# A change to a kernel

A Trainium2 kernel in raw Bass. Each change is traced through the code before it is run; then its result is given, and at the end why.

## The inputs

From the reference program:

~~~python
kernel_name = 'mk_hybrid_d1_jaxref_r8_99d317'
~~~

The reference program's inputs, by name, type and shape:

~~~text
L0_attn_a_x: float32 [16, 512, 128]
L0_attn_a_qkv_w: float32 [128, 384]
L0_attn_a_qkv_b: float32 [384]
L0_attn_a_out_w: float32 [128, 128]
L0_attn_a_out_b: float32 [128]
L0_attn_b_W_in: float32 [512, 128]
L0_attn_b_W_x: float32 [40, 256]
L0_attn_b_W_dt: float32 [256, 8]
L0_attn_b_b_dt: float32 [256]
L0_attn_b_A_log: float32 [256, 16]
L0_attn_b_W_bc: float32 [32, 256]
L0_attn_b_W_zy: float32 [256, 256]
L0_attn_b_W_mix: float32 [256, 256]
L0_attn_b_D: float32 [256]
L0_attn_b_ln_gamma: float32 [256]
L0_attn_b_ln_beta: float32 [256]
L0_attn_b_W_out: float32 [128, 256]
L0_ffn_router_w: float32 [8, 128]
L0_ffn_gate_w: float32 [8, 128, 256]
L0_ffn_gate_b: float32 [8, 256]
L0_ffn_up_w: float32 [8, 128, 256]
L0_ffn_up_b: float32 [8, 256]
L0_ffn_down_w: float32 [8, 256, 128]
L0_ffn_down_b: float32 [8, 128]
~~~

## The kernel

This version passes the check below. Parts that the changes do not touch are left out, as marked.

~~~python
from contextlib import ExitStack
import numpy as np
import concourse.bass as bass
from concourse import mybir
P = 128
F32 = mybir.dt.float32
BF16 = mybir.dt.bfloat16
U32 = mybir.dt.uint32
ALU = mybir.AluOpType
ACT = mybir.ActivationFunctionType
AX = mybir.AxisListType.X
B, T, DM = 16, 512, 128
TB = T // P
NH, HD = 16, 8
HG = 4
SCALE = HD ** -0.5
PARTS = 3
SLOTS = PARTS * PARTS
QR = SLOTS * HD
BIAS = 96
K_SLOTS = ((5, 7), (1, 8), (2, 4))
# ... lines 22 to 24 left out
DI, NS, DR = 256, 16, 8
DB = DI // P
GC = 8
NG = DI // GC
NR = 32 // GC
ITERS, STEP, EPS = 8, 0.99, 1e-5
TH = T // 2
# ... lines 32 to 43 stand in the diff
    def __init__(self, seq, section, turn=0):
        self.seq, self.section, self.turn = seq, section, turn
class Signal:
    def __init__(self, sem, before, turn, behind, unit=1):
        self.sem, self.n, self.unit = sem, (before, turn, behind), unit
        self.seen = [0, 0, 0]
        self.total = before + ITERS * turn + behind
    def up(self, at):
        self.seen[at.section] += 1
        return self.unit
    def count(self, at, k):
        before, turn, _ = self.n
        skipped = (0, before, before + ITERS * turn)[at.section]
        value = at.seq * (self.total * self.unit) + (skipped + k) * self.unit
        return value + at.turn * (turn * self.unit) if at.section == 1 else value
    def last(self, at):
        return self.count(at, self.seen[at.section])
def hybrid_kernel(nc, t, out):
    with ExitStack() as ctx:
        sems = []
        def sb(name, shape, dt=F32):
            return ctx.enter_context(nc.sbuf_tensor(name, shape, dt))
        def signal(name, before=0, turn=0, behind=0, unit=1):
            s = Signal(ctx.enter_context(nc.semaphore(name)), before, turn, behind, unit)
            sems.append((name, s))
            return s
        ps = ctx.enter_context(nc.psum_tensor("ps", [P, 8, 512], F32))
# ... lines 71 to 94 left out
        x_in = sb("x_in", [P, TB, DM])
        x_res = sb("x_res", [P, TB, DM])
        x_out = sb("x_out", [P, TB, DM])
        xnT = sb("xnT", [P, T])
        stats = sb("stats", [P, TB, 6])
        meanvar = sb("meanvar", [P, TB, 2])
        std = sb("std", [P, TB])
        rstd = sb("rstd", [P, TB])
# ... lines 103 to 106 left out
        def piece(n):
            at, used[0] = used[0], used[0] + n
            assert used[0] <= NG * T
            return region[:, at:at + n]
        work = sb("work", [P, (NHID + NPROD) * TH])
        scan_in = sb("scan_in", [P, 2, HB, NG, NS, GC])
# ... lines 113 to 117 left out
        def ring(at, n):
            return work[:, at * T:(at + n) * T].rearrange("p (k t) -> p k t", t=T)
        slots = piece(2 * TB * NH * QR // 2).bitcast(BF16).rearrange(
# ... lines 121 to 133 stand in the diff
        rsum = sb("rsum", [P, TB, HG])
        attn = work[:, 6 * T:7 * T].rearrange("p (b c) -> p b c", b=TB)
        attnT = work[:, 7 * T:8 * T]
# ... lines 137 to 147 left out
        yT = sb("yT", [P, DB, T + 1])
# ... lines 149 to 156 left out
        b_norm = sb("b_norm", [P, HB, NS])
# ... lines 158 to 174 left out
        x_loaded = signal("x_loaded", 1, unit=16)
        x_free = signal("x_free", 1)
# ... lines 177 to 183 stand in the diff
                self.std = signal(name + "_std", *n)
# ... lines 185 to 192 stand in the diff
        repeated_a = signal("repeated_a", PARTS)
        repeated_v = signal("repeated_v", 1)
        qk_turned = signal("qk_turned", NH)
        qk_copied = signal("qk_copied", NH)
        v_zero = signal("v_zero", 1)
        v_ready = signal("v_ready", 1)
# ... lines 199 to 270 left out
        z2_silu = signal("z2_silu", behind=1)
# ... lines 272 to 274 left out
        bank = lambda n: ps[:, n, :]
        blocks = lambda n: ps[:, n, :].rearrange("p (b c) -> p b c", b=TB)
        wide = ps[:, 5:7, :].rearrange("p k c -> p (k c)").rearrange("p (b c) -> p b c", b=TB)
        du_groups = lambda tb: du[:, tb, :].rearrange("p (g c) -> p g c", c=GC)
# ... lines 279 to 281 left out
        repeated = lambda e: delta[:, :, ge * GC * e:ge * GC * (e + 1)].rearrange(
            "p b (g o c) -> p b g o c", o=1, c=GC).broadcast_to([P, TB, ge, NS, GC])
        turned = ps[0:QR, 5, :].bitcast(BF16).rearrange("p (k t) -> p k t", k=2)
        qk_slots = slots.rearrange("p k b h s c -> p k (b h) s c")
        half5 = ps[:, 5, :].rearrange("p (b c) -> p b c", b=HB)
# ... lines 287 to 292 stand in the diff
            out_t = out.rearrange("b (k p) c -> b p k c", p=P)
            eng.dma_start(x_in[:], x_t[0]).then_inc(x_loaded.sem, 16)
# ... lines 295 to 299 left out
            def load_experts():
                for dst, name in ((gate_w, "gate_w"), (up_w, "up_w"), (down_w, "down_w")):
                    eng.dma_start(dst, t[name]).then_inc(experts_loaded.sem, 16)
            load_experts()
            with eng.Fori(0, B - 1) as b:
                eng.wait_ge(x_free.sem, b + 1)
                eng.dma_start(x_in[:], x_t[b + 1]).then_inc(x_loaded.sem, 16)
                eng.wait_ge(z2_done.sem, b + 1)
# ... lines 308 to 313 stand in the diff
            eng.dma_start(out_t[B - 1], x_out[:]).then_inc(stored.sem, 16)
            eng.wait_ge(stored.sem, 16 * (B + 1))
            eng.wait_ge(experts_loaded.sem, 16 * 3 * (B + 1))
            x_loaded.seen[0] = x_free.n[0]
            stored.seen[2] = 1
            experts_loaded.seen[2] = 3
        @block.tensor
        def _(eng):
            def turn_norm(at, n, dst):
                eng.wait_ge(n.xn.sem, n.xn.count(at, 1))
# ... lines 324 to 336 stand in the diff
                        eng.wait_ge(repeated_v.sem, repeated_v.count(at, 1))
                    else:
# ... lines 339 to 407 left out
                eng.wait_ge(o_normed.sem, o_normed.count(at, NH // HG))
                for tb in range(TB):
                    mm = eng.transpose(blocks(7)[:, tb, :], attn[:, tb, :], ident[:])
                mm.then_inc(a_turned.sem, a_turned.up(at))
                eng.wait_ge(a_copied.sem, a_copied.count(at, 1))
                for tb in range(TB):
# ... lines 414 to 420 stand in the diff
                for tb in range(TB):
                    mm = eng.matmul(ps[:, 5, tb * NE:(tb + 1) * NE], xnT[:, tb * P:(tb + 1) * P],
# ... lines 423 to 436 left out
                def down(e):
                    eng.wait_ge(hidden.sem, hidden.count(at, FB * (e + 1)))
                    if e >= 2:
                        eng.wait_ge(summed.sem, summed.count(at, e - 1))
                    for tb in range(TB):
                        for f in range(FB):
                            mm = eng.matmul(blocks(6 + e % 2)[:, tb, :],
                                            hid[:, e % 2, f, tb * P:(tb + 1) * P],
                                            down_w[:, e, f, :], start=(tb == 0 and f == 0),
                                            stop=(tb == TB - 1 and f == FB - 1))
                    mm.then_inc(downed.sem, downed.up(at))
# ... lines 448 to 450 left out
                for tb in range(TB):
                    mm = eng.transpose(ps[0:NE, 5, tb * P:(tb + 1) * P], rt[:, 7, tb, :], ident[:])
                mm.then_inc(c_turned.sem, c_turned.up(at))
                eng.wait_ge(comb_copied.sem, comb_copied.count(at, 1))
                for tb in range(TB):
                    mm = eng.matmul(blocks(4)[:, tb, :], cT[:, tb * P:(tb + 1) * P], down_b[:],
# ... lines 457 to 468 stand in the diff
                for h in range(DB):
                    mm = eng.matmul(bank(5 + h), w["w_in"][:, h * P:(h + 1) * P], xnT[:],
# ... lines 471 to 572 left out
            def scan_unit(at, hf, ks, filled, kb, kf):
                other = 1 - hf
                follows = kb is not None
                for p in range(NG // 2):
# ... lines 577 to 599 left out
                    if p == (PE_Y if follows else 3) and kf is not None:
                        front_y(at, other, kf)
                    if p == (PE_C if follows else 6) and kf is not None:
                        front_c(at, other, kf)
# ... lines 604 to 621 stand in the diff
                    for h in range(DB):
                        mm = eng.matmul(blocks(2)[:, tb, :], gy[:, h, tb * P:(tb + 1) * P],
                                        w["w_out"][:, h, :], start=(tb == 0 and h == 0),
                                        stop=(tb == TB - 1 and h == DB - 1))
                mm.then_inc(o2_done.sem, o2_done.up(at))
# ... lines 627 to 632 stand in the diff
                mixture(at)
                ssm_inputs(at)
# ... lines 635 to 639 left out
                at = Place(b, 2)
                scan_unit(at, 1, 0, 0, 0, None)
# ... lines 642 to 663 stand in the diff
                        eng.wait_ge(heads_zero.sem, heads_zero.count(at, 1))
                    if h >= QUAD:
                        eng.wait_ge(rescored.sem, rescored.count(at, TB * (h - QUAD + 1)))
                    eng.activation(heads[0:QR, h % QUAD], turned, ACT.Copy
                                   ).then_inc(qk_copied.sem, qk_copied.up(at))
                def exp(h, kb):
                    eng.wait_ge(rescored.sem, rescored.count(at, TB * h + kb + 1))
                    if h >= HG and h % HG == 0:
                        eng.wait_ge(weighed.sem, weighed.count(at, h - HG + kb + 1))
                    eng.activation(probsT[:, h % HG, kb, :], bank(3 + (TB * h + kb) % 2), ACT.Exp,
                                   scale=SCALE).then_inc(exped.sem, exped.up(at))
                def copy_out(c):
                    eng.wait_ge(weighed.sem, weighed.count(at, TB * (c + 1)))
                    eng.activation(oT, bank(7), ACT.Copy).then_inc(o_copied.sem, o_copied.up(at))
                copy_head(0)
                copy_head(1)
                for h in range(NH + AHEAD + 2):
                    behind = h - AHEAD
                    for b in range(TB):
                        if 0 <= behind < NH:
                            exp(behind, b)
                    if behind >= HG and behind % HG == 0:
                        copy_out(behind // HG - 1)
                    if h + 2 < NH:
# ... lines 688 to 695 stand in the diff
                    e, f = divmod(u, FB)
                    eng.wait_ge(gated.sem, gated.count(at, u + 1))
                    if u >= 2:
                        eng.wait_ge(hidden.sem, hidden.count(at, u - 1))
                    eng.activation(gs[:, u % 2, :], bank(u % 2), ACT.Silu,
                                                 bias=w["gate_b"][:, e, f:f + 1]).then_inc(silued.sem, silued.up(at))
                for u in range(4):
                    silu(u)
                eng.wait_ge(c_turned.sem, c_turned.count(at, 1))
# ... lines 705 to 712 stand in the diff
                    ps[:, 5:7, :].rearrange("p h t -> p (h t)"), ACT.Copy).then_inc(xT_copied.sem, xT_copied.up(at))
                eng.wait_ge(dt_done.sem, dt_done.count(at, 1))
                eng.activation(dtlow[0:DR, :], ps[0:DR, 4, :], ACT.Copy).then_inc(dt_copied.sem, dt_copied.up(at))
# ... lines 716 to 719 left out
                eng.activation(sp[1], sp[1], ACT.Exp, scale=-1.0).then_inc(dl_exp.sem, dl_exp.up(at))
# ... lines 721 to 728 left out
                for g in range(NG):
                    eng.wait_ge(dl_rep.sem, dl_rep.count(at, g + 1))
                    eng.activation(da[:, g, :], bank(RING[g % 4]), ACT.Exp,
                                   scale=decay[:, g:g + 1]).then_inc(da_ready.sem, da_ready.up(at))
# ... lines 733 to 737 left out
            def front_c(at, hf, kf):
                eng.wait_ge(c_rep.sem, c_rep.count(at, kf + 1))
                eng.activation(crep[:, hf, :], ps[:, 7, TH:T], ACT.Copy).then_inc(c_copied.sem, c_copied.up(at))
            def fill(at, hf, kf):
                eng.wait_ge(du_done.sem, du_done.count(at, kf + 1))
                eng.wait_ge(b_ready.sem, b_ready.count(at, kf + 1))
# ... lines 744 to 749 stand in the diff
                front_c(at, hf, kf)
                fill(at, hf, kf)
            def back(at, hf, kb, last):
                cols = slice(hf * TH + 1, (hf + 1) * TH + 1)
                if not last:
                    for h in range(DB):
                        ins = eng.activation(ytmp[:, h, :], yT[:, h, cols], ACT.Identity,
                                             bias=beta_s[:, h:h + 1], scale=1.0 - STEP)
                    ins.then_inc(ytmp_done.sem, ytmp_done.up(at))
                eng.wait_ge(nsummed.sem, nsummed.count(at, LAG + NG // 4 * kb))
                eng.activation(yscT[:].rearrange("p h t -> p (h t)"), bank(3),
                                                 ACT.Copy).then_inc(ysc_copied.sem, ysc_copied.up(at))
                eng.wait_ge(zvar.sem, zvar.count(at, kb + 1))
                eng.activation(std[:, 0:HB], meanvar[:, 0:HB, 1], ACT.Sqrt, bias=eps[:]).then_inc(zstd.sem, zstd.up(at))
                eng.wait_ge(znmr.sem, znmr.count(at, kb + 1))
                for tb in range(HB):
                    ins = eng.activation(vn[:, tb, :], half5[:, tb, :], ACT.Identity,
                                         bias=nmr[:, tb:tb + 1], scale=rstd[:, tb:tb + 1])
                ins.then_inc(v_done.sem, v_done.up(at))
                if last:
                    eng.wait_ge(vt_done.sem, vt_done.count(at, kb + 1))
                    for h in range(DB):
                        ins = eng.activation(yT[:, h, cols], ps[:, 5, h * TH:(h + 1) * TH], ACT.Identity,
                                             bias=w["beta"][:, h:h + 1], scale=w["gamma"][:, h:h + 1])
                    ins.then_inc(y_ready.sem, y_ready.up(at))
# ... lines 775 to 784 stand in the diff
                mixture(at)
                ssm_inputs(at)
# ... lines 787 to 791 left out
                        front(turn, hf, hf)
                at = Place(b, 2)
# ... lines 794 to 807 stand in the diff
                eng.wait_ge(vchain.sem, vchain.last(at))
                hold(eng)
                for tb in range(nb):
                    ins = eng.bn_aggr(meanvar[:, tb, :], stats[:, tb, :])
# ... lines 812 to 879 stand in the diff
                    eng.tensor_reduce(smax[:, h % 2, qb:qb + 1], bank(u % 3), AX, ALU.max
                                      ).then_inc(maxed.sem, maxed.up(at))
                def split_max(h):
                    eng.wait_ge(maxed.sem, maxed.count(at, TB * (h + 1)))
                    high = smax_b[:, h % 2, :, 0]
                    eng.tensor_copy(high, smax[:, h % 2, :]).then_inc(vchain.sem, vchain.up(at))
                    eng.wait_ge(vchain.sem, vchain.last(at))
# ... lines 887 to 892 left out
                def normalise(c):
                    eng.wait_ge(o_turned.sem, o_turned.count(at, c + 1))
                    o = blocks(7).rearrange("p b (j r) -> p b j r", r=32)
                    eng.reciprocal(rsum[:], o[:, :, :, HD]).then_inc(vchain.sem, vchain.up(at))
                    eng.wait_ge(vchain.sem, vchain.last(at))
                    dst = attn[:, :, c * HG * HD:(c + 1) * HG * HD].rearrange("p b (j r) -> p b j r", r=HD)
                    eng.tensor_tensor(
                        dst, o[:, :, :, 0:HD],
                        rsum[:].rearrange("p b (j o) -> p b j o", o=1).broadcast_to([P, TB, HG, HD]),
                        ALU.mult).then_inc(o_normed.sem, o_normed.up(at))
                for h in range(NH + AHEAD + 2):
# ... lines 904 to 909 left out
                    if h < NH:
                        split_max(h)
                    if behind > HG and behind % HG == 1:
# ... lines 913 to 919 stand in the diff
                per_token = lambda v: v.rearrange("p (b o) -> p b o", o=1).broadcast_to([P, TB, NE])
                eng.tensor_reduce(rs[:, 0], logits, AX, ALU.max).then_inc(vchain.sem, vchain.up(at))
                eng.wait_ge(vchain.sem, vchain.last(at))
                eng.tensor_tensor(rt[:, 0], logits, per_token(rs[:, 0]), ALU.subtract).then_inc(r_shift.sem, r_shift.up(at))
                eng.wait_ge(r_exp.sem, r_exp.count(at, 1))
                eng.tensor_reduce(rs[:, 1], rt[:, 1], AX, ALU.add).then_inc(vchain.sem, vchain.up(at))
                eng.wait_ge(vchain.sem, vchain.last(at))
                eng.reciprocal(rs[:, 2], rs[:, 1]).then_inc(vchain.sem, vchain.up(at))
                eng.wait_ge(vchain.sem, vchain.last(at))
                eng.tensor_tensor(rt[:, 2], rt[:, 1], per_token(rs[:, 2]), ALU.mult).then_inc(vchain.sem, vchain.up(at))
                eng.wait_ge(vchain.sem, vchain.last(at))
                hold(eng)
                for tb in range(TB):
                    ins = eng.max(top[:, tb, :], rt[:, 2, tb, :])
                ins.then_inc(vchain.sem, vchain.up(at))
                eng.wait_ge(vchain.sem, vchain.last(at))
                hold(eng)
                for tb in range(TB):
                    ins = eng.max_index(topi[:, tb, :], top[:, tb, :], rt[:, 2, tb, :])
                ins.then_inc(vchain.sem, vchain.up(at))
                eng.wait_ge(vchain.sem, vchain.last(at))
                eng.tensor_copy(topf[:], topi[:]).then_inc(vchain.sem, vchain.up(at))
                eng.wait_ge(vchain.sem, vchain.last(at))
# ... lines 943 to 957 left out
                eng.tensor_tensor(rt[:, 7], rt[:, 6], per_token(rs[:, 2]), ALU.mult).then_inc(r_comb.sem, r_comb.up(at))
                def hide(u):
# ... lines 960 to 964 left out
                    eng.scalar_tensor_tensor(
                        out=hid[:, e % 2, f, :], in0=bank(2 + u % 2), scalar=w["up_b"][:, e, f:f + 1],
                        in1=gs[:, u % 2, :], op0=ALU.add, op1=ALU.mult).then_inc(hidden.sem, hidden.up(at))
                def add_expert(e):
                    eng.wait_ge(downed.sem, downed.count(at, e + 1))
                    to = dst if e == NE - 1 else acc
                    for tb in range(TB):
                        ins = eng.scalar_tensor_tensor(
                            out=to[:, tb, :], in0=blocks(6 + e % 2)[:, tb, :],
                            scalar=rt[:, 7, tb, e:e + 1], in1=acc[:, tb, :], op0=ALU.mult, op1=ALU.add)
                    ins.then_inc(summed.sem, summed.up(at))
                    if e == NE - 1:
                        return ins
                    eng.wait_ge(summed.sem, summed.count(at, e + 1))
                for u in range(4):
                    hide(u)
# ... lines 981 to 986 stand in the diff
                    add_expert(e)
# ... lines 988 to 993 stand in the diff
            def ssm_inputs(at):
                norm(at, n_ssm, x_res)
                eng.memset(yT[:], 0.0).then_inc(y_ready.sem, y_ready.up(at))
# ... lines 997 to 1004 left out
                eng.wait_ge(vchain.sem, vchain.last(at))
                eng.scalar_tensor_tensor(out=sp[2], in0=sp[2], scalar=-1.0, in1=sp[1],
                                         op0=ALU.add, op1=ALU.subtract).then_inc(vchain.sem, vchain.up(at))
                eng.wait_ge(vchain.sem, vchain.last(at))
                eng.tensor_tensor(sp[2], sp[2], flat, ALU.mult).then_inc(vchain.sem, vchain.up(at))
                eng.wait_ge(vchain.sem, vchain.last(at))
                eng.tensor_tensor(sp[2], sp[0], sp[2], ALU.subtract).then_inc(vchain.sem, vchain.up(at))
                eng.wait_ge(vchain.sem, vchain.last(at))
                eng.wait_ge(dl_ln.sem, dl_ln.count(at, 1))
                eng.tensor_tensor(flat, sp[2], sp[3], ALU.add).then_inc(dl_ready.sem, dl_ready.up(at))
# ... lines 1015 to 1021 left out
                for e in range(EXPAND):
# ... lines 1023 to 1026 left out
                    for tb in range(HB):
                        ins = eng.tensor_tensor(
# ... lines 1029 to 1040 left out
            def front_bc(at, hf, kf):
# ... lines 1042 to 1047 left out
                eng.tensor_reduce(ss[:], bcq[:].rearrange("p b k n -> p (b k) n"),
                                                 AX, ALU.add).then_inc(ss_done.sem, ss_done.up(at))
            def front_norm(at, hf, kf):
                eng.wait_ge(nrm_done.sem, nrm_done.count(at, kf + 1))
                eng.tensor_scalar(rn[:], nrm[:], EPS, None, ALU.max).then_inc(vchain.sem, vchain.up(at))
                eng.wait_ge(vchain.sem, vchain.last(at))
                eng.reciprocal(rn[:], rn[:]).then_inc(vchain.sem, vchain.up(at))
                eng.wait_ge(vchain.sem, vchain.last(at))
                r = rn[:].rearrange("p (b k) -> p k b", k=2)
                eng.tensor_tensor(
                    c_norm[:], bcs[:, :, 1, :].rearrange("p b (n o) -> p b n o", o=1).broadcast_to([P, HB, NS, GC]),
                    r[:, 1].rearrange("p (b o q) -> p b o q", o=1, q=1).broadcast_to([P, HB, NS, GC]),
                    ALU.mult).then_inc(c_ready.sem, c_ready.up(at))
                eng.tensor_tensor(
                    b_norm[:], bcs[:, :, 0, :],
                    r[:, 0].rearrange("p (b o) -> p b o", o=1).broadcast_to([P, HB, NS]), ALU.mult).then_inc(b_ready.sem, b_ready.up(at))
            def front_du(at, hf, kf):
                eng.wait_ge(u_done.sem, u_done.count(at, kf + 1))
                eng.tensor_tensor(du[:], half6, delta[:, hf * HB:(hf + 1) * HB, :],
                                                 ALU.mult).then_inc(du_done.sem, du_done.up(at))
            def fill(at, hf, kf, ns):
                if ns[0] == 0:
                    eng.wait_ge(du_done.sem, du_done.count(at, kf + 1))
                    eng.wait_ge(b_ready.sem, b_ready.count(at, kf + 1))
# ... lines 1072 to 1078 stand in the diff
                moments(at, half5, zvar, HB)
            def back_norm(at, hf, kb):
                eng.wait_ge(zstd.sem, zstd.count(at, kb + 1))
                eng.reciprocal(rstd[:, 0:HB], std[:, 0:HB]).then_inc(vchain.sem, vchain.up(at))
                eng.wait_ge(vchain.sem, vchain.last(at))
                eng.scalar_tensor_tensor(
                    out=nmr[:, 0:HB], in0=meanvar[:, 0:HB, 0], scalar=-1.0, in1=rstd[:, 0:HB],
                    op0=ALU.mult, op1=ALU.mult).then_inc(znmr.sem, znmr.up(at))
            def back_y(at, hf, kb):
                eng.wait_ge(vt_done.sem, vt_done.count(at, kb + 1))
                eng.wait_ge(ytmp_done.sem, ytmp_done.count(at, kb + 1))
                for h in range(DB):
                    ins = eng.scalar_tensor_tensor(
                        out=yT[:, h, hf * TH + 1:(hf + 1) * TH + 1], in0=ps[:, 5, h * TH:(h + 1) * TH],
                        scalar=gamma_s[:, h:h + 1], in1=ytmp[:, h, :], op0=ALU.mult, op1=ALU.add)
                ins.then_inc(y_ready.sem, y_ready.up(at))
            def scan_unit(at, hf, ks, kb, kf):
                other = 1 - hf
                follows = kb is not None
                for s in range(NG):
# ... lines 1099 to 1107 left out
                    if hf == 0 and s % NHID == NHID - 1:
# ... lines 1109 to 1111 left out
                        eng.wait_ge(vchain.sem, vchain.last(at))
# ... lines 1113 to 1119 left out
                    if kf is not None:
                        if s == (DVE_BC if follows else 8):
                            front_bc(at, other, kf)
                        if s == (DVE_BCN if follows else 11):
                            front_norm(at, other, kf)
# ... lines 1125 to 1131 stand in the diff
                eng.tensor_tensor(gy, gz, yT[:, :, 1:T + 1], ALU.mult).then_inc(gy_done.sem, gy_done.up(at))
                eng.wait_ge(o2_done.sem, o2_done.count(at, 1))
                eng.tensor_tensor(x_res[:], blocks(2), x_res[:], ALU.add).then_inc(x3_ready.sem, x3_ready.up(at))
# ... lines 1135 to 1144 left out
            ins = eng.tensor_scalar(mix_y[:], w["w_mix"][:], -1.0, None, ALU.mult)
            ins.then_inc(prepared_v, 1)
            eng.wait_ge(prepared_v, 1)
            for h in range(DB):
                ins = eng.tensor_tensor(mix_y[:, h, h * P:(h + 1) * P], mix_y[:, h, h * P:(h + 1) * P],
                                        ident[:], ALU.add)
            ins.then_inc(prepared_v, 1)
            eng.wait_ge(prepared_v, 2)
            for h in range(DB):
# ... lines 1154 to 1159 stand in the diff
                eng.wait_ge(x1_ready.sem, x1_ready.count(at, 1))
                mixture(at, x_res, None)
# ... lines 1162 to 1168 left out
                at = Place(b, 2)
                scan_unit(at, 1, 0, 0, None)
# ... lines 1171 to 1177 stand in the diff
                sums = NG // 4 * ks + (LAG if carried else 0)
                for p in range(NG // 2):
                    eng.wait_ge(scanned.sem, scanned.count(at, NG * ks + 2 * p + 2))
                    if p == 0:
                        eng.wait_ge(c_copied.sem, c_copied.count(at, ready))
# ... lines 1183 to 1185 left out
                    eng.tensor_tensor(
                        prod[:, s:s + 2, :], hst[:, s:s + 2, :],
                        crep[:, hf:hf + 1, :].broadcast_to([P, 2, TH]), ALU.mult).then_inc(prod_done.sem, prod_done.up(at))
# ... lines 1189 to 1197 left out
        for name, s in sems:
# ... lines 1199 to 1201 left out
def kernel(**inputs):
# ... lines 1203 to 1208 left out
    angles = np.arange(T, dtype=np.float32)[:, None] * freqs[None, :].astype(np.float32)
    cosine = np.cos(angles.astype(np.float64)).astype(np.float32)
    sine = np.sin(angles.astype(np.float64)).astype(np.float32)
# ... lines 1212 to 1244 left out
~~~

## The check

Each version is built for the chip and then run in the instruction-level simulator with its race detector on. The run must end, and the outputs must be finite and agree with the reference within bounds. A version can fail by a data race, a semaphore race, a deadlock, NaN or inf, wrong values, a read of memory that it has not written, or a refusal by the build. The simulator fills memory that was never written with NaN and refuses most reads of bytes that still belong to an earlier tile.

## Change 1, to the kernel above

~~~diff
--- before.py
+++ after.py
@@ -32,12 +32,15 @@
 HB = TH // P
 RING = (0, 1, 2, 4)
 NHID, NPROD = 8, 8
-PE_X, PE_Z, PE_V, PE_Y, PE_C, PE_D = 3, 3, 7, 9, 11, 15
-DVE_VAR, DVE_NORM, DVE_Y, DVE_BC, DVE_BCN, DVE_DU, DVE_FILL = 7, 9, 12, 16, 18, 19, 22
+PE_X, PE_Z, PE_V, PE_Y, PE_C, PE_D = 3, 3, 7, 9, 10, 13
+DVE_VAR, DVE_NORM, DVE_Y, DVE_BC, DVE_BCN, DVE_DU, DVE_FILL = 7, 9, 12, 16, 18, 18, 22
+ACT_FILL = 4
 EXPAND = 4
 FIRST_C = 15
 AHEAD = 2
 MAX_AT = 3
+PE_START, ACT_START = (1, 2, 3), (4, 7, 14, 15)
+DVE_START = ((1,), (2,), (3,), (4,), (5,), (6,), (7,), (8, 9))
 LAG = 2
 ORDER = [16 * h + NR * q + r for h in range(DB) for r in range(NR) for q in range(4)]
 class Place:
@@ -121,13 +124,14 @@
             "p (k b h s c) -> p k b h s c", k=2, b=TB, h=NH, s=SLOTS)
         heads_flat = piece(QUAD * 2 * T // 2)
         heads = heads_flat.bitcast(BF16).rearrange("p (h k t) -> p h k t", h=QUAD, k=2)
+        left = piece(2 * TB * DM)
+        xnT_next = piece(T)
         probsT = piece(HG * TB * T).rearrange("p (j k t) -> p j k t", j=HG, k=TB)
         vaug_flat = third[:, 10240:12288]
         vaug = vaug_flat.rearrange("p (b h r) -> p b h r", b=TB, h=NH)
         qkv = scr[:, 0:TB * 384].rearrange("p (b c) -> p b c", b=TB)
         rot = scr[:, 1536:2560].rearrange("p (b c) -> p b c", b=TB)
         rtmp = scr[:, 2560:3584].rearrange("p (k b c) -> p k b c", k=2, b=TB)
-        left = ring(0, 2).rearrange("p k t -> p (k t)")
         smax = sb("smax", [P, 2, TB])
         smax_b = sb("smax_b", [P, 2, TB, 2], BF16)
         oT = work[:, 5 * T:6 * T]
@@ -177,7 +181,7 @@
         experts_loaded = signal("experts_loaded", behind=3, unit=16)
         out_ready = signal("out_ready", behind=1)
         stored = signal("stored", behind=1, unit=16)
-        vchain = signal("vchain", 63, 16, 20)
+        vchain = signal("vchain", 55, 16, 20)
         class Norm:
             def __init__(self, name, *n):
                 self.var = signal(name + "_var", *n)
@@ -185,8 +189,10 @@
                 self.xn = signal(name + "_xn", *n)
                 self.turned = signal(name + "_turned", *n)
                 self.xnT = signal(name + "_xnT", *n)
+        nchain = signal("nchain", 7)
         n_att, n_moe, n_ssm = Norm("na", 1), Norm("nm", 1, 0, 1), Norm("ns", 1)
-        qkv_done = signal("qkv_done", 1)
+        qkv_done = signal("qkv_done", 2)
+        qkv_taken = signal("qkv_taken", 2)
         rot_done = signal("rot_done", 1)
         heads_zero = signal("heads_zero", 1)
         part_done = signal("part_done", PARTS)
@@ -287,6 +293,12 @@
         half6 = ps[:, 6, :].rearrange("p (b c) -> p b c", b=HB)
         n_loads = len(WEIGHTS) + 2
         block = ctx.enter_context(nc.Block())
+        def begin_with(start, steps):
+            seen = [list(s.seen) for _, s in sems]
+            for step in range(steps):
+                start(Place(0, 0), step)
+            for (_, s), before in zip(sems, seen):
+                s.seen[:] = before
         @block.sync
         def _(eng):
             x_t = t["x"].rearrange("b (k p) c -> b p k c", p=P)
@@ -308,6 +320,8 @@
                 load_experts()
                 eng.wait_ge(out_ready.sem, b + 1)
                 eng.dma_start(out_t[b], x_out[:]).then_inc(stored.sem, 16)
+            eng.wait_ge(x_free.sem, B)
+            eng.dma_start(x_in[:], x_t[B - 1]).then_inc(x_loaded.sem, 16)
             eng.wait_ge(z2_done.sem, B)
             load_experts()
             eng.wait_ge(out_ready.sem, B)
@@ -324,13 +338,20 @@
                 for tb in range(TB):
                     mm = eng.transpose(dst[:, tb, :], xn[:, tb, :], ident[:])
                 mm.then_inc(n.turned.sem, n.turned.up(at))
+            def start(at, step):
+                if step == 0:
+                    turn_norm(at, n_att, blocks(5))
+                if step in (1, 2):
+                    if step == 1:
+                        eng.wait_ge(n_att.xnT.sem, n_att.xnT.count(at, 1))
+                    else:
+                        eng.wait_ge(qkv_taken.sem, qkv_taken.count(at, 1))
+                    for k in range(2):
+                        tb = 2 * (step - 1) + k
+                        mm = eng.matmul(ps[:, 4 + k, 0:3 * DM], xnT_next[:, tb * P:(tb + 1) * P],
+                                        w["qkv_w"][:], start=True, stop=True)
+                    mm.then_inc(qkv_done.sem, qkv_done.up(at))
             def attention(at):
-                turn_norm(at, n_att, blocks(4))
-                eng.wait_ge(n_att.xnT.sem, n_att.xnT.count(at, 1))
-                for tb in range(TB):
-                    mm = eng.matmul(ps[:, tb, 0:3 * DM], xnT[:, tb * P:(tb + 1) * P], w["qkv_w"][:],
-                                    start=True, stop=True)
-                mm.then_inc(qkv_done.sem, qkv_done.up(at))
                 def turn_head(h):
                     if h == 0:
                         eng.wait_ge(repeated_a.sem, repeated_a.count(at, PARTS))
@@ -414,7 +435,7 @@
                     mm = eng.matmul(blocks(6)[:, tb, :], attnT[:, tb * P:(tb + 1) * P],
                                     w["out_w"][:], start=(tb == 0), stop=(tb == TB - 1))
                 mm.then_inc(projected.sem, projected.up(at))
-            def mixture(at):
+            def mixture(at, coming=None):
                 turn_norm(at, n_moe, blocks(4))
                 eng.wait_ge(experts_loaded.sem, experts_loaded.count(at, 3 if at.section == 0 else 6))
                 eng.wait_ge(n_moe.xnT.sem, n_moe.xnT.count(at, 1))
@@ -457,12 +478,12 @@
                                     start=(tb == 0), stop=(tb == TB - 1))
                 mm.then_inc(biased.sem, biased.up(at))
                 for e in range(NE):
+                    down(e)
                     if e < NE - 2:
-                        down(e)
                         into(2 * e + 4)
                         into(2 * e + 5)
-                    else:
-                        down(e)
+                    if coming is not None and e in PE_START:
+                        start(coming, PE_START.index(e))
             def ssm_inputs(at):
                 turn_norm(at, n_ssm, blocks(4))
                 eng.wait_ge(n_ssm.xnT.sem, n_ssm.xnT.count(at, 1))
@@ -604,18 +625,28 @@
                     if p == PE_D:
                         if kf is None:
                             eng.wait_ge(y_ready.sem, y_ready.count(at, 1))
+                            gate_y(0)
                         back_d(at, hf)
+                    if kf is None and p == PE_D - 3:
+                        gate_x()
                 if kf is None:
                     for k in range(NG // 4 - LAG, NG // 4):
                         sum_states(at, ks, k)
+            def gate_y(hf):
+                for e in range(DB):
+                    for h in range(DB):
+                        mm = eng.matmul(ps[:, 6 + e, hf * TH:(hf + 1) * TH],
+                                        w["w_zy"][:, h, e * P:(e + 1) * P],
+                                        yT[:, h, hf * TH:(hf + 1) * TH],
+                                        start=False, stop=(hf == 1 and h == DB - 1))
+                return mm
+            def gate_x():
+                for e in range(DB):
+                    eng.matmul(bank(6 + e), w["w_in"][:, DI + e * P:DI + (e + 1) * P], xnT[:],
+                               start=True, stop=False)
             def ssm_output(at):
                 eng.wait_ge(y_ready.sem, y_ready.count(at, 2))
-                for e in range(DB):
-                    eng.matmul(bank(e), w["w_in"][:, DI + e * P:DI + (e + 1) * P], xnT[:],
-                               start=True, stop=False)
-                    for h in range(DB):
-                        mm = eng.matmul(bank(e), w["w_zy"][:, h, e * P:(e + 1) * P], yT[:, h, 0:T],
-                                        start=False, stop=(h == DB - 1))
+                mm = gate_y(1)
                 mm.then_inc(z2_done.sem, z2_done.up(at))
                 eng.wait_ge(gy_done.sem, gy_done.count(at, 1))
                 for tb in range(TB):
@@ -627,6 +658,7 @@
             eng.wait_ge(stored.sem, 16)
             eng.wait_ge(loaded, 16 * n_loads)
             eng.wait_ge(prepared, 1)
+            begin_with(start, len(PE_START))
             with eng.Fori(0, B) as b:
                 at = Place(b, 0)
                 attention(at)
@@ -642,22 +674,28 @@
                 back_z(at, 1, 1)
                 back_v(at, 1, 1)
                 ssm_output(at)
-                mixture(at)
+                mixture(at, Place(b + 1, 0))
         @block.scalar
         def _(eng):
             def root(at, n):
                 eng.wait_ge(n.var.sem, n.var.count(at, 1))
                 eng.activation(std[:], meanvar[:, :, 1], ACT.Sqrt, bias=eps[:]).then_inc(n.std.sem, n.std.up(at))
+            def copy_turned(at, n, dst, src):
                 eng.wait_ge(n.turned.sem, n.turned.count(at, 1))
-                eng.activation(xnT[:], bank(4), ACT.Copy).then_inc(n.xnT.sem, n.xnT.up(at))
-            def attention(at):
-                root(at, n_att)
-                for part in range(PARTS):
+                eng.activation(dst, src, ACT.Copy).then_inc(n.xnT.sem, n.xnT.up(at))
+            def start(at, step):
+                if step == 0:
+                    root(at, n_att)
+                if step == 1:
+                    copy_turned(at, n_att, xnT_next, bank(5))
+                if step >= 2:
+                    part = step - 2
                     eng.wait_ge(part_done.sem, part_done.count(at, part + 1))
                     s = PARTS * part
                     eng.activation(qk_slots[:, 0, :, s + 1:s + 3, :],
                                    qk_slots[:, 0, :, s:s + 1, :].broadcast_to([P, TB * NH, 2, HD]),
                                    ACT.Copy).then_inc(repeated_a.sem, repeated_a.up(at))
+            def attention(at):
                 def copy_head(h):
                     eng.wait_ge(qk_turned.sem, qk_turned.count(at, h + 1))
                     if h == 0:
@@ -688,8 +726,9 @@
                         copy_head(h + 2)
                 eng.wait_ge(a_turned.sem, a_turned.count(at, 1))
                 eng.activation(attnT, bank(7), ACT.Copy).then_inc(a_copied.sem, a_copied.up(at))
-            def mixture(at):
+            def mixture(at, coming=None):
                 root(at, n_moe)
+                copy_turned(at, n_moe, xnT[:], bank(4))
                 eng.wait_ge(r_shift.sem, r_shift.count(at, 1))
                 eng.activation(rt[:, 1], rt[:, 0], ACT.Exp).then_inc(r_exp.sem, r_exp.up(at))
                 def silu(u):
@@ -705,8 +744,14 @@
                 eng.activation(cT[:], ps[0:NE, 5, :], ACT.Copy).then_inc(comb_copied.sem, comb_copied.up(at))
                 for u in range(4, NE * FB):
                     silu(u)
+                    if coming is not None and u in ACT_START:
+                        start(coming, ACT_START.index(u))
+                if coming is not None:
+                    for step in range(len(ACT_START), 2 + PARTS):
+                        start(coming, step)
             def ssm_inputs(at):
                 root(at, n_ssm)
+                copy_turned(at, n_ssm, xnT[:], bank(4))
                 eng.wait_ge(xT_done.sem, xT_done.count(at, 1))
                 eng.activation(
                     xT.rearrange("p h t -> p (h t)"),
@@ -744,6 +789,9 @@
                 for n in range(NS):
                     ins = eng.activation(scan_in[:, hf, 0, :, n, :], du_groups(0), ACT.Copy,
                                          scale=b_norm[:, 0, n:n + 1])
+                for n in range(NS - ACT_FILL, NS):
+                    ins = eng.activation(scan_in[:, hf, 1, :, n, :], du_groups(1), ACT.Copy,
+                                         scale=b_norm[:, 1, n:n + 1])
                 ins.then_inc(filled_a.sem, filled_a.up(at))
             def front(at, hf, kf):
                 front_root(at, hf, kf)
@@ -775,10 +823,11 @@
             def ssm_output(at):
                 eng.wait_ge(z2_done.sem, z2_done.count(at, 1))
                 eng.activation(gz.rearrange("p h t -> p (h t)"),
-                                              ps[:, 0:2, :].rearrange("p h t -> p (h t)"), ACT.Silu).then_inc(z2_silu.sem, z2_silu.up(at))
+                                              ps[:, 6:8, :].rearrange("p h t -> p (h t)"), ACT.Silu).then_inc(z2_silu.sem, z2_silu.up(at))
             eng.wait_ge(loaded, 16 * n_loads)
             eng.activation(decay[:], w["a_log"][:], ACT.Exp).then_inc(prep_a, 1)
             eng.wait_ge(prepared, 1)
+            begin_with(start, 2 + PARTS)
             with eng.Fori(0, B) as b:
                 at = Place(b, 0)
                 attention(at)
@@ -794,14 +843,14 @@
                 back(at, 0, 0, True)
                 back(at, 1, 1, True)
                 ssm_output(at)
-                mixture(at)
+                mixture(at, Place(b + 1, 0))
         @block.vector
         def _(eng):
             def hold(eng):
                 holds.append(len(holds))
                 eng.memset(held[:, holds[-1]:holds[-1] + 1], 0.0)
             holds = []
-            def moments(at, src, done, nb=TB):
+            def moments(at, src, done, nb=TB, vchain=vchain):
                 for tb in range(nb):
                     ins = eng.bn_stats(stats[:, tb, :], src[:, tb, :])
                 ins.then_inc(vchain.sem, vchain.up(at))
@@ -812,68 +861,83 @@
                 ins.then_inc(done.sem, done.up(at))
             def norm(at, n, src):
                 moments(at, src, n.var)
+                scale(at, n, src, vchain)
+            def scale(at, n, src, chain):
                 eng.wait_ge(n.std.sem, n.std.count(at, 1))
-                eng.reciprocal(rstd[:], std[:]).then_inc(vchain.sem, vchain.up(at))
-                eng.wait_ge(vchain.sem, vchain.last(at))
+                eng.reciprocal(rstd[:], std[:]).then_inc(chain.sem, chain.up(at))
+                eng.wait_ge(chain.sem, chain.last(at))
                 for tb in range(TB):
                     ins = eng.tensor_scalar(xn[:, tb, :], src[:, tb, :], meanvar[:, tb, 0:1],
                                             rstd[:, tb:tb + 1], ALU.subtract, ALU.mult)
                 ins.then_inc(n.xn.sem, n.xn.up(at))
-            def attention(at):
-                eng.wait_ge(x_loaded.sem, x_loaded.count(at, 1))
-                norm(at, n_att, x_in)
-                eng.tensor_tensor(x_res[:], x_in[:],
-                                  w["out_b"][:].rearrange("p (o c) -> p o c", o=1).broadcast_to([P, TB, DM]),
-                                  ALU.add)
-                eng.memset(smax[:], 0.0).then_inc(x_free.sem, x_free.up(at))
-                eng.memset(heads_flat[64:BIAS], 0.0)
-                eng.memset(heads[BIAS:BIAS + 2, :, 1], -1.0).then_inc(heads_zero.sem, heads_zero.up(at))
-                eng.memset(vaug_flat, 0.0).then_inc(v_zero.sem, v_zero.up(at))
-                eng.wait_ge(qkv_done.sem, qkv_done.count(at, 1))
-                eng.tensor_tensor(
-                    qkv, ps[:, 0:4, 0:3 * DM],
-                    w["qkv_b"][:].rearrange("p (o c) -> p o c", o=1).broadcast_to([P, TB, 3 * DM]), ALU.add).then_inc(vchain.sem, vchain.up(at))
-                eng.wait_ge(vchain.sem, vchain.last(at))
-                qk = qkv[:, :, 0:2 * DM].rearrange("p b (h j two) -> p two b h j", two=2, j=4)
-                even, odd = qk[:, 0], qk[:, 1]
-                r = rot.rearrange("p b (h two j) -> p two b h j", two=2, j=4)
-                ta = rtmp[:, 0].rearrange("p b (h j) -> p b h j", j=4)
-                tc = rtmp[:, 1].rearrange("p b (h j) -> p b h j", j=4)
-                angles = [w[n][:].rearrange("p b (o j) -> p b o j", o=1).broadcast_to([P, TB, 2 * NH, 4])
-                          for n in ("cosine", "sine")]
-                for half, (first, second, op) in enumerate(((even, odd, ALU.subtract), (odd, even, ALU.add))):
-                    eng.tensor_tensor(ta, first, angles[0], ALU.mult)
-                    eng.tensor_tensor(tc, second, angles[1], ALU.mult).then_inc(vchain.sem, vchain.up(at))
-                    eng.wait_ge(vchain.sem, vchain.last(at))
-                    ins = eng.tensor_tensor(r[:, half], ta, tc, op)
-                    if half == 0:
-                        ins.then_inc(vchain.sem, vchain.up(at))
-                        eng.wait_ge(vchain.sem, vchain.last(at))
-                ins.then_inc(rot_done.sem, rot_done.up(at))
+            def start(at, step):
+                if step == 0:
+                    eng.wait_ge(x_loaded.sem, x_loaded.count(at, 1))
+                    moments(at, x_in, n_att.var, TB, nchain)
+                if step == 1:
+                    scale(at, n_att, x_in, nchain)
+                if step == 2:
+                    eng.tensor_tensor(x_res[:], x_in[:],
+                                      w["out_b"][:].rearrange("p (o c) -> p o c", o=1).broadcast_to([P, TB, DM]),
+                                      ALU.add)
+                    eng.memset(smax[:], 0.0).then_inc(x_free.sem, x_free.up(at))
+                    eng.memset(heads_flat[64:BIAS], 0.0)
+                    eng.memset(heads[BIAS:BIAS + 2, :, 1], -1.0).then_inc(heads_zero.sem, heads_zero.up(at))
+                if step in (3, 4):
+                    k = step - 3
+                    eng.wait_ge(qkv_done.sem, qkv_done.count(at, k + 1))
+                    eng.tensor_tensor(
+                        qkv[:, 2 * k:2 * k + 2], ps[:, 4:6, 0:3 * DM],
+                        w["qkv_b"][:].rearrange("p (o c) -> p o c", o=1).broadcast_to([P, 2, 3 * DM]),
+                        ALU.add).then_inc(qkv_taken.sem, qkv_taken.up(at))
+                if step == 5:
+                    eng.wait_ge(qkv_taken.sem, qkv_taken.count(at, 2))
+                    qk = qkv[:, :, 0:2 * DM].rearrange("p b (h j two) -> p two b h j", two=2, j=4)
+                    even, odd = qk[:, 0], qk[:, 1]
+                    r = rot.rearrange("p b (h two j) -> p two b h j", two=2, j=4)
+                    ta = rtmp[:, 0].rearrange("p b (h j) -> p b h j", j=4)
+                    tc = rtmp[:, 1].rearrange("p b (h j) -> p b h j", j=4)
+                    angles = [w[n][:].rearrange("p b (o j) -> p b o j", o=1).broadcast_to([P, TB, 2 * NH, 4])
+                              for n in ("cosine", "sine")]
+                    for half, (first, second, op) in enumerate(((even, odd, ALU.subtract), (odd, even, ALU.add))):
+                        eng.tensor_tensor(ta, first, angles[0], ALU.mult)
+                        eng.tensor_tensor(tc, second, angles[1], ALU.mult).then_inc(nchain.sem, nchain.up(at))
+                        eng.wait_ge(nchain.sem, nchain.last(at))
+                        ins = eng.tensor_tensor(r[:, half], ta, tc, op)
+                        if half == 0:
+                            ins.then_inc(nchain.sem, nchain.up(at))
+                            eng.wait_ge(nchain.sem, nchain.last(at))
+                    ins.then_inc(rot_done.sem, rot_done.up(at))
                 first = [qk_slots[:, :, :, PARTS * n, :] for n in range(PARTS)]
                 full = rot.rearrange("p b (k h c) -> p k b h c", k=2, c=HD)
                 rest = left.rearrange("p (k n c) -> p k n c", k=2, c=HD)
-                eng.wait_ge(rot_done.sem, rot_done.count(at, 1))
-                eng.tensor_copy(slots[:, :, :, :, 0, :], full).then_inc(part_done.sem, part_done.up(at))
-                eng.wait_ge(part_done.sem, part_done.count(at, 1))
-                eng.tensor_tensor(left.rearrange("p (k b h c) -> p k b h c", k=2, b=TB, c=HD), full,
-                                  slots[:, :, :, :, 0, :], ALU.subtract).then_inc(vchain.sem, vchain.up(at))
-                eng.wait_ge(vchain.sem, vchain.last(at))
-                eng.tensor_copy(first[1], rest).then_inc(part_done.sem, part_done.up(at))
-                eng.wait_ge(part_done.sem, part_done.count(at, 2))
-                eng.tensor_tensor(first[2], rest, first[1], ALU.subtract).then_inc(part_done.sem, part_done.up(at))
-                for part, (low, high) in enumerate(K_SLOTS):
-                    if part == PARTS - 1:
-                        eng.wait_ge(part_done.sem, part_done.count(at, PARTS))
-                    ins = eng.tensor_copy(
-                        qk_slots[:, 1, :, low:high + 1:high - low, :],
-                        qk_slots[:, 1, :, PARTS * part:PARTS * part + 1, :].broadcast_to([P, TB * NH, 2, HD]))
-                ins.then_inc(repeated_v.sem, repeated_v.up(at))
-                eng.wait_ge(v_zero.sem, v_zero.count(at, 1))
-                eng.memset(vaug[:, :, :, HD:HD + 1], 1.0).then_inc(vchain.sem, vchain.up(at))
-                eng.wait_ge(vchain.sem, vchain.last(at))
-                eng.tensor_copy(
-                    vaug[:, :, :, 0:HD], qkv[:, :, 2 * DM:].rearrange("p b (h c) -> p b h c", c=HD)).then_inc(v_ready.sem, v_ready.up(at))
+                if step == 6:
+                    eng.wait_ge(rot_done.sem, rot_done.count(at, 1))
+                    eng.tensor_copy(slots[:, :, :, :, 0, :], full).then_inc(part_done.sem, part_done.up(at))
+                    eng.wait_ge(part_done.sem, part_done.count(at, 1))
+                    eng.tensor_tensor(left.rearrange("p (k b h c) -> p k b h c", k=2, b=TB, c=HD), full,
+                                      slots[:, :, :, :, 0, :], ALU.subtract).then_inc(nchain.sem, nchain.up(at))
+                    eng.wait_ge(nchain.sem, nchain.last(at))
+                if step == 7:
+                    eng.tensor_copy(first[1], rest).then_inc(part_done.sem, part_done.up(at))
+                    eng.wait_ge(part_done.sem, part_done.count(at, 2))
+                    eng.tensor_tensor(first[2], rest, first[1], ALU.subtract).then_inc(part_done.sem, part_done.up(at))
+                if step == 8:
+                    for part, (low, high) in enumerate(K_SLOTS):
+                        if part == PARTS - 1:
+                            eng.wait_ge(part_done.sem, part_done.count(at, PARTS))
+                        ins = eng.tensor_copy(
+                            qk_slots[:, 1, :, low:high + 1:high - low, :],
+                            qk_slots[:, 1, :, PARTS * part:PARTS * part + 1, :].broadcast_to([P, TB * NH, 2, HD]))
+                    ins.then_inc(repeated_v.sem, repeated_v.up(at))
+                if step == 9:
+                    eng.memset(vaug_flat, 0.0).then_inc(v_zero.sem, v_zero.up(at))
+                    eng.wait_ge(v_zero.sem, v_zero.count(at, 1))
+                    eng.memset(vaug[:, :, :, HD:HD + 1], 1.0).then_inc(nchain.sem, nchain.up(at))
+                    eng.wait_ge(nchain.sem, nchain.last(at))
+                    eng.tensor_copy(
+                        vaug[:, :, :, 0:HD], qkv[:, :, 2 * DM:].rearrange("p b (h c) -> p b h c", c=HD)).then_inc(v_ready.sem, v_ready.up(at))
+            def attention(at):
                 def rowmax(h, qb):
                     u = TB * h + qb
                     eng.wait_ge(scored.sem, scored.count(at, u + 1))
@@ -913,7 +977,7 @@
                         normalise(behind // HG - 1)
                 eng.wait_ge(projected.sem, projected.count(at, 1))
                 eng.tensor_tensor(x_res[:], blocks(6), x_res[:], ALU.add).then_inc(x1_ready.sem, x1_ready.up(at))
-            def mixture(at, dst, ready):
+            def mixture(at, dst, ready, coming=None):
                 norm(at, n_moe, x_res)
                 eng.wait_ge(routed.sem, routed.count(at, 1))
                 logits = ps[:, 5, 0:TB * NE].rearrange("p (b e) -> p b e", b=TB)
@@ -981,6 +1045,8 @@
                 eng.wait_ge(biased.sem, biased.count(at, 1))
                 eng.tensor_tensor(acc, blocks(4), x_res[:], ALU.add).then_inc(vchain.sem, vchain.up(at))
                 eng.wait_ge(vchain.sem, vchain.last(at))
+                if coming is not None:
+                    start(coming, 0)
                 for e in range(NE):
                     if e == NE - 1 and ready is not None:
                         eng.wait_ge(stored.sem, stored.count(at, 1))
@@ -988,6 +1054,9 @@
                     if e < NE - 2:
                         hide(2 * e + 4)
                         hide(2 * e + 5)
+                    if coming is not None:
+                        for step in DVE_START[e]:
+                            start(coming, step)
                 eng.wait_ge(summed.sem, summed.count(at, NE))
                 if ready is not None:
                     eng.memset(rs[:, 0], 0.0).then_inc(ready.sem, ready.up(at))
@@ -1072,7 +1141,7 @@
                 for n in ns:
                     ins = eng.tensor_scalar(scan_in[:, hf, 1, :, n, :], du_groups(1),
                                             b_norm[:, 1, n:n + 1], None, ALU.mult)
-                if ns[-1] == NS - 1:
+                if ns[-1] == NS - ACT_FILL - 1:
                     ins.then_inc(filled_v.sem, filled_v.up(at))
             def back_var(at, hf, kb):
                 eng.wait_ge(z_done.sem, z_done.count(at, kb + 1))
@@ -1125,7 +1194,7 @@
                         if s == (DVE_DU if follows else 14):
                             front_du(at, other, kf)
                         n = 2 * (s - DVE_FILL)
-                        if 0 <= n < NS:
+                        if 0 <= n < NS - ACT_FILL:
                             fill(at, other, kf, (n, n + 1))
             def ssm_output(at):
                 eng.wait_ge(z2_silu.sem, z2_silu.count(at, 1))
@@ -1154,6 +1223,7 @@
                 ins = eng.tensor_tensor(mix_yd[:, h, :], mix_y[:, h, :], w["skip"][:], ALU.mult)
             ins.then_inc(prepared, 1)
             eng.wait_ge(prepared, 1)
+            begin_with(start, 10)
             with eng.Fori(0, B) as b:
                 at = Place(b, 0)
                 attention(at)
@@ -1171,7 +1241,7 @@
                 back_var(at, 1, 1)
                 back_norm(at, 1, 1)
                 ssm_output(at)
-                mixture(at, x_out, out_ready)
+                mixture(at, x_out, out_ready, Place(b + 1, 0))
         @block.gpsimd
         def _(eng):
             def scan_unit(at, hf, ks, ready, carried):
~~~

### Trace

1. Hunks, in order.
- Constants: PE_C 11→10, PE_D 15→13, DVE_DU 19→18. New are ACT_FILL, PE_START=(1,2,3), ACT_START=(4,7,14,15) and DVE_START with eight tuples.
- `left` and a new `xnT_next` become pieces of `region`.
- vchain goes 63→55. nchain (7) and qkv_taken (2) are new, and qkv_done becomes 2.
- `begin_with` emits a prologue and restores `seen`. The sync queue gains one more x_in load.
- PE: `start` holds the transpose into bank 5 and qkv into banks 4 and 5. `mixture` gets `coming`. `gate_x` and `gate_y` move z2 to banks 6 and 7.
- ACT: `root` is split from `copy_turned`. `start` has 5 steps, the first four called inside the silu loop and the last after it. The fill takes n = 12..15 of block 1, and Silu reads banks 6:8.
- DVE: `attention`'s head becomes `start` steps 0..9, called in `mixture`, step 0 just before the expert loop and steps 1..9 in it. The fill stops at n = 11.

2. Does nchain count to 7? bn_stats is 1, the reciprocal is 2, half 0 gives ta/tc 3 and result 4, half 1 gives ta/tc 5, `left` is 6, and the vaug memset is 7. Removed from vchain are moments 1, reciprocal 1, qkv 1, rot 3, `left` 1 and vaug 1, which is 8: 63−8=55. In `moments` the parameter named `vchain` shadows the outer one, so the inner wait also uses nchain. The counts agree.

3. Region space. slots = 2·4·16·72/2 = 4608; heads = QUAD·512, whose QUAD line is left out. With QUAD=4 that is 2048. left = 2·4·128 = 1024, xnT_next = 512, probsT = 4·4·512 = 8192. The sum is 16384, and the assert allows NG·T = 32·512 = 16384. It fits exactly if nothing unseen calls `piece`.

4. x_in loads. The prologue consumes load 1 and raises x_free to 1. Sync trip 0 then loads x[1], and vector trip 0 waits for x_loaded 32 in start 0. At the last trip vector wants B+1 loads. Sync has issued 1 + (B−1) + 1 = B+1, the last behind `x_free.sem, B`, which trip B−2 supplies. This chain is live.

5. Banks 4 and 5 during `mixture`. Is the transpose into bank 5 at e=1 ordered after ACT's cT read? PE waited on comb_copied before the bias matmuls. Is qkv into bank 4 ordered after DVE's `acc = blocks(4) + x_res`? DVE waits vchain after that add, then signals na_var. From there na_std, na_xn, na_turned and na_xnT lead to PE's wait. The second qkv pair waits `qkv_taken.count(at, 1)`, after DVE's read of both banks. The next heads' use of bank 5 waits for repeated_a and repeated_v, both later than the two reads. Ordered.

6. x_res is rewritten in step 2 at e=1. Its last reader in this mixture is the acc add, earlier on DVE and waited for. Where acc itself lives is left out; likewise scr, xn and third, so their aliasing stays open.

7. The three interleaved streams, for liveness. Sizes: DVE_START is indexed by e and its last tuple must run, so NE=8. `hide(2 * e + 4)` and `hide(2 * e + 5)` are two units per expert, so FB=2 and there are 16 units, u=0..15.

First trip. DVE does hide(0..3), the acc add and start 0 (var). PE does down(0), into(4), into(5). ACT does silu(4), then ACT_START.index(4)=0, `root`, which waits na_var, already issued by DVE. Then silu(5). DVE does add(0), hide(4), hide(5), start 1 (waits na_std, then xn). Live.

e=1: PE does down(1), into(6), into(7), then turn_norm waits xn, which DVE signals in its e=0 body. ACT does silu(6), silu(7), then start 1 waits turned, which PE gives after into(7). DVE does add(1), hide(6), hide(7), start 2. Live.

e=2 and 3: PE waits xnT, which ACT gives after silu(7). DVE step 3 waits qkv_done 1, PE step 2 waits qkv_taken 1, and DVE step 4 waits qkv_done 2. None of these needs a later silu. Live.

8. Late trips. DVE at e=4 does add(4), hide(12), hide(13), start 5 (rot). DVE at e=5 does add(5), hide(14), hide(15), and only then DVE_START[5]=(6,), step 6. Step 6 holds the first increment of part_done: `eng.tensor_copy(slots[:, :, :, :, 0, :], full).then_inc(part_done.sem, ...)`.

ACT at u=14 does silu(14), then `if coming is not None and u in ACT_START: start(coming, ACT_START.index(u))`. index(14)=2, so part=0 and the line is `eng.wait_ge(part_done.sem, part_done.count(at, part + 1))`. silu(15) comes behind this on the same queue, and the Trainium skill's PSUM page gives the ScalarE and VectorE queues as strict FIFO.

9. Can part_done reach that value otherwise? For coming=Place(1,0), count = 1·3+1 = 4. The prologue gave exactly 3 (steps 6 and 7: one in step 6, two in step 7). The fourth is DVE's step 6 in this mixture, with no other incrementer printed. So ACT stands at value 3 until DVE passes hide(15).

10. Does hide(15) need silu(15)? It computes with `in1=gs[:, u % 2, :]`, i.e. gs[:,1], written by `eng.activation(gs[:, u % 2, :], ... ACT.Silu ...)` for u=15. Its wait lines (960 to 964) are left out. A correct hide must wait for silued of unit 15, and the signal `silued` exists for this. The section 0 mixture passes with the same helper and no start calls. So DVE waits for silued of u=15, ACT waits for part_done 4, and each lies behind the other. If hide did not wait, it would race in both versions.

11. Could PE break the cycle? PE e=6 down(6) waits hidden 14 (units 0..13), which is available. down(7) waits hidden 16, which includes u=15, so PE stalls too. Nothing increments part_done or issues silu(15). The cycle holds in trip b=0 on every schedule. The prologue does not show it, since there ACT runs its steps with no silu between them.

12. The remaining places. u=15 with index 3 waits part_done for part 1, given by DVE step 7 at e=6 after add(6). It would be live if reached.
- Fill split: ACT writes n=12..15 of block 1 and DVE n=0..11 (s=22..27), with `ns[-1] == 11` firing once. The DVE first-front call is left out.
- gate_x writes banks 6 and 7 at p=10 of the last unit with kf None, so no front is in flight there. The last readers' ordering passes through left-out waits.
- The prologue adds one held column, whose size is unseen.

13. Weighing. The aliasing and first-fill questions rest on unseen lines. The cycle of steps 8 to 11 rests on printed order plus the one wait that hide must have, and holds on every schedule. The forecast is a hang in the first section 2 mixture: ACT at part_done, DVE at silued for unit 15, PE at hidden 16.

Verdict before the run: it deadlocks (chance of passing: 5 in 100).

### Result

The version deadlocked.

~~~text
DeadlockException: Deadlock detected!
simulate(): machine quiescent with 8 timeline(s) still parked — deadlock:
  Core 0: DVE waits for ACT, ACT waits for DVE.
  The program has branches, so an instruction said to be still to come may never run.
  Core 0: DVE is stuck at I-5285 (TensorScalarPtr, kernel.py:1029): silued (Sem161) is 31 and must be >= 32. ACT I-2929 (Activation, kernel.py:739) adds 1 on each pass of its loop, and ACT is stuck in that loop at I-3354; 31 more instructions would add to it.
  Core 0: ACT is stuck at I-3354 (Activation, kernel.py:695): part_done (Sem130) is 3 and must be >= 4. DVE I-5287 (TensorCopy, kernel.py:916) would add 1, but comes 1 instruction after I-5285, where DVE is stuck; 2 more instructions would add to it.
  Core 0: PE is stuck at I-2522 (EventSemaphore, just before kernel.py:464): hidden (Sem162) is 31 and must be >= 32. DVE I-4002 (TensorScalarPtr, kernel.py:1029) adds 1 on each pass of its loop, and DVE is stuck in that loop at I-5285; 31 more instructions would add to it.
  Core 0: SP is stuck at I-5836 (FusedRegOps, just before kernel.py:322): out_ready (Sem107) is 0 and must be >= 1. DVE I-5328 (Memset, kernel.py:1062) would add 1, but comes 26 instructions after I-5285, where DVE is stuck.
  Core 0: PL is stuck at I-5983 (FusedRegOps, just before kernel.py:1256): scanned (Sem193) is 576 and must be >= 578. DVE I-4238 (TensorScalarPtr, kernel.py:1172) adds 1 on each pass of its loop, a
~~~

## Trying a fix

Steps 8 to 11 found it: ACT at part_done 3 of 4 holds back silu(15), DVE needs silued 32 (31), and PE needs hidden 32 (31). The entry 14 in `ACT_START` set it off. ACT must issue silu(15) first; dropping 14 does that and leaves DVE's spread alone.

~~~diff
--- before.py
+++ after.py
@@ -40,5 +40,5 @@
 AHEAD = 2
 MAX_AT = 3
-PE_START, ACT_START = (1, 2, 3), (4, 7, 14, 15)
+PE_START, ACT_START = (1, 2, 3), (4, 7, 15)
 DVE_START = ((1,), (2,), (3,), (4,), (5,), (6,), (7,), (8, 9))
 LAG = 2
~~~

ACT's step 2 now follows silu(15), so DVE can pass hide(15) and reach step 6. Steps 3 and 4 run after the loop through `range(len(ACT_START), 2 + PARTS)`, so all five steps are still emitted in order and no signal count changes. The run had already ended the first scan. Still untested are steps 6 to 9 inside the mixture, with unseen aliases of `region` and `third`, and the later trips. A pass is likely. Chance of passing: 86 in 100.

The patched version passed the check.

The run confirms that the order is live through all trips, steps 6 to 9 in the mixture included; the patched version was not run on a chip. The patch cures the cycle and gives up only the part 0 copy's place between `silu(14)` and `silu(15)`. "ACT must issue silu(15) first" is too strong: moving DVE step 6 to `DVE_START[4]`, ahead of `hide(15)`, would also break the cycle by the printed order.

## Why change 1 failed

The rule is that a queue's later increment cannot meet a wait of another engine while an earlier wait on that queue needs something which that engine issues later. It follows from the code and the message, and from the PSUM page's strict FIFO for ScalarE and VectorE. Before the change the repeat copies ran in `attention`, with no silu behind them that DVE's part_done steps needed. A chip would hang too (not run).

The trace in hindsight. The forecast was right. Steps 8 to 11 decided it, and they hold. Step 10 rested on the left-out wait of `hide`, and step 7 inferred NE = 8 and FB = 2. The silued target, two mixtures of 16 units, settles that wait and the product NE·FB = 16. Step 3's QUAD = 4 was a guess. The aliasing doubts of step 6 and the left-out first-front call of step 12 are settled in the simulator only, by the patched version, which keeps those lines.

To carry over. When work of a next iteration is interleaved into several in-order engine queues by index tables, check for each inserted wait that its increment on the other engine does not sit behind a wait for something this engine issues later; check the last units of the loop, where the prologue's uninterleaved copy shows nothing.
